# A change to a kernel

A Trainium2 kernel in raw Bass. Each change is traced through the code before it is run; then its result is given, and at the end why.

## The inputs

The reference program's inputs, by name, type and shape:

~~~text
x: float32 [1250, 1024]
src: int32 [20000]
dst: int32 [20000]
L0_gnn_W: float32 [4, 1024, 256]
L0_gnn_a_l: float32 [4, 256]
L0_gnn_a_r: float32 [4, 256]
L0_ffn_rail_maker: float32 [4, 64, 16, 16]
L0_ffn_rail_up_proj: float32 [4, 64, 64, 16]
L0_ffn_w_cproj: float32 [1024, 16384]
L1_gnn_W: float32 [1024, 1024]
L1_gnn_b: float32 [1024]
L1_ffn_w1s: float32 [1024, 256]
L1_ffn_w2s: float32 [1024, 256]
L1_ffn_w3s: float32 [256, 1024]
L1_ffn_W1: float32 [8, 1024, 256]
L1_ffn_W2: float32 [8, 1024, 256]
L1_ffn_W3: float32 [8, 256, 1024]
L1_ffn_Wg: float32 [1024, 8]
~~~

## The kernel

This version passes the check below. Parts that the changes do not touch are left out, as marked.

~~~python
from contextlib import ExitStack
import concourse.bass as bass
from concourse import mybir
F32 = mybir.dt.float32
F32R = mybir.dt.float32r
F16 = mybir.dt.float16
I32 = mybir.dt.int32
U16 = mybir.dt.uint16
ALU = mybir.AluOpType
ACT = mybir.ActivationFunctionType
AX = mybir.AxisListType
NODES = 1250
DIM = 1024
EDGES = 20000
HEADS = 4
P = 125
TILES = NODES // P
# ... lines 18 to 20 left out
HEAD_F = DIM // HEADS
KT = DIM // 128
BANK = 512
RAILS = 64
# ... lines 25 to 37 left out
XN_UP = 256.0
# ... lines 39 to 44 left out
PICKS = 16
GATE_DOWN = 28
OUT_DOWN = 2.0 ** (GATE_DOWN - 2 * W_UP) / XN_UP
class Core:
    spent = []
    def __init__(self, nc, ctx, stage):
        self.nc, self.ctx, self.stage = nc, ctx, stage
    def sb(self, name, shape, dt):
        return self.ctx.enter_context(self.nc.sbuf_tensor(f"{self.stage}_{name}", shape, dt))
    def ps(self, name, shape):
        return self.ctx.enter_context(self.nc.psum_tensor(f"{self.stage}_{name}", shape, F32))
    def sem(self, name):
        semaphore = self.nc.alloc_semaphore(f"{self.stage}_{name}")
        self.spent.append(semaphore)
        return semaphore
# ... lines 60 to 71 left out
def opening(nc, ident, room, counts, ct, cnt, deg, indeg, X_all, x, w, a_l, a_r, z_d, el, er, src, dst, maker, up, combs, scales, spare, eps):
    OCTETS = RAILS // 8
    LATE = 6
    X = X_all[0:P]
    with ExitStack() as ctx:
# ... lines 77 to 89 left out
        begin, before = c.sb("begin", [TILES, 1], F32), c.sb("before", [TILES, TILES], F32)
# ... lines 91 to 95 left out
        warm = c.sb("warm", [1, 1], F32)
        wz = c.sb("wz", [128, KT, DIM], F32)
        rows = c.sb("rows", [128, 2, DIM], F32)
        stat = c.sb("stat", [P, TILES, 2, 6], F32)
        mean_var, std, rstd = c.sb("mean_var", [P, TILES, 2], F32), c.sb("std", [P, TILES], F32), c.sb("rstd", [P, TILES], F32)
        xn = c.sb("xn", [P, DIM], F32)
# ... lines 102 to 110 left out
        lent = room[:, 0:2 * (4096 + 4096 + 512 + 2048)].bitcast(F32)
# ... lines 112 to 124 left out
        width_set, offset_out, warm_set = c.sem("width_set"), c.sem("offset_out"), c.sem("warm_set")
# ... lines 126 to 131 left out
        stat_set, std_set, rstd_set, xn_set = c.sem("stat_set"), c.sem("std_set"), c.sem("rstd_set"), c.sem("xn_set")
# ... lines 133 to 141 left out
        with nc.Block() as block:
# ... lines 143 to 198 left out
            def _(dve):
# ... lines 200 to 244 left out
                def stats(n, lo, hi):
# ... lines 246 to 250 left out
                    for t in range(lo, hi):
                        ag = nc.vector.bn_aggr(mean_var[:, t, :], stat[:, t, :, :])
# ... lines 253 to 257 left out
                def normalise(t):
                    if t >= 1:
                        dve.wait_ge(x_turned, t)
                    nc.vector.tensor_scalar(xn[:], X[:, t, :], mean_var[:, t, 0:1], rstd[:, t:t + 1],
                                            ALU.subtract, ALU.mult).then_inc(xn_set, 1)
# ... lines 263 to 345 left out
            def _(pe):
# ... lines 347 to 378 left out
                nc.tensor.transpose(ps_z[0:TILES, 1, 0:2 * GROUPS], ends_col[:, 0:1].broadcast_to((2 * GROUPS, TILES)),
                                    ident[0:2 * GROUPS, 0:2 * GROUPS]).then_inc(ends_out, 1)
# ... lines 381 to 415 left out
            def _(act):
                def root(n, lo, hi):
                    act.wait_ge(stat_set, 2 * n + 2)
                    nc.scalar.activation(std[:, lo:hi], mean_var[:, lo:hi, 1], ACT.Sqrt, bias=eps[:]).then_inc(std_set, 1)
# ... lines 420 to 427 left out
                def z_copy(t, half):
# ... lines 429 to 432 left out
                    nc.scalar.copy(z[:, half * BANK:(half + 1) * BANK], ps_z[:, half, :]).then_inc(z_set, 1)
                act.wait_ge(warm_set, 1)
# ... lines 435 to 445 left out
                for t in range(TILES):
# ... lines 447 to 464 left out
                    for a, b in ((0, 4), (4, 8), (8, TILES)):
                        cp = nc.scalar.copy(ct[:, a:b, t * P:(t + 1) * P], ps_t[0:P, a // 4, 0:(b - a) * P]
# ... lines 467 to 469 left out
                    if t + 1 < TILES:
                        x_copy(t + 1)
                    if t == 1:
# ... lines 473 to 479 stand in the diff
    DEEP = 4
    TAKE_LAG = 3
    BANKS = 8
    with ExitStack() as ctx:
        c = Core(nc, ctx, "att")
        row_a, row_b = c.sb("row_a", [P, HEADS, NODES], F32), c.sb("row_b", [P, HEADS, NODES], F32)
        zh = c.sb("zh", [P, HEADS, TILES, ZW], F32)
        max_el, top, peak = [c.sb(n, [P, TILES, HEADS], F32) for n in ("max_el", "top", "peak")]
        col_a, col_b, el_low = [c.sb(n, [P, TILES, HEADS], F32) for n in ("col_a", "col_b", "el_low")]
        root = c.sb("root", [P, TILES], F32)
        total, inv = c.sb("total", [P, BANKS], F32), c.sb("inv", [P, BANKS], F32)
        far = c.sb("far", [P, 1], F32)
        z_in = [c.sem(f"z_in{k}") for k in range(HEADS)]
        edgeless, maxed, cols_set = c.sem("edgeless"), c.sem("maxed"), c.sem("cols_set")
        rows_turned, rows_set, far_set = c.sem("rows_turned"), c.sem("rows_set"), c.sem("far_set")
        ones_set, root_set, dis_set = c.sem("ones_set"), c.sem("root_set"), c.sem("dis_set")
        with ExitStack() as inner:
            ci = Core(nc, inner, "rows")
            no_edge = [spare[k][0:P, 0:NODES] for k in range(2)]
            junk = [spare[k][0:P, NODES:NODES + NODES // 2].bitcast(mybir.dt.bfloat16) for k in range(2)]
            ps_row = [ci.ps(f"ps_row{k}", [128, 3, BANK]) for k in range(2)]
            with nc.Block() as block:
                @block.sync
                def _(sp):
                    for h in range(HEADS):
                        rows_to(sp, zh[:, h, :, 0:HEAD_F], z_d.rearrange("(t p) (h f) -> p h t f", p=P, h=HEADS)[:, h], z_in[h])
                @block.gpsimd
                def _(pool):
                    nc.gpsimd.memset(zh[:, :, :, HEAD_F:ZW], 1.0).then_inc(ones_set, 1)
                @block.vector
                def _(dve):
                    nc.vector.memset(far[:], -FAR).then_inc(far_set, 1)
                    nc.vector.tensor_scalar(el_low[:], el[:], SLOPE, None, ALU.mult)
                    for t in range(TILES):
                        dve.wait_ge(edgeless, t + 1)
                        for h in range(HEADS):
# ... lines 516 to 520 left out
                            nc.vector.tensor_tensor_reduce(junk[n % 2], row_a[:, h, :], no_edge[t % 2], 1.0, FAR,
                                                           ALU.subtract, ALU.max, max_el[:, t, h:h + 1]).then_inc(maxed, 1)
                    dve.wait_ge(maxed, HEADS * TILES)
                    nc.vector.tensor_tensor(top[:], max_el[:], er[:], ALU.add).then_inc(cols_set, 1)
# ... lines 525 to 527 left out
                    nc.vector.tensor_tensor(col_a[:], er[:], peak[:], ALU.subtract).then_inc(cols_set, 1)
                    nc.vector.scalar_tensor_tensor(col_b[:], er[:], SLOPE, peak[:], ALU.mult,
                                                   ALU.subtract).then_inc(cols_set, 1)
                    dve.wait_ge(root_set, 1)
                    nc.vector.reciprocal(dis[:], root[:]).then_inc(dis_set, 1)
                    dve.wait_ge(dis_set, 1)
                @block.scalar
                def _(act):
# ... lines 536 to 540 left out
                    def mask(t):
                        if t >= 2:
                            act.wait_ge(maxed, HEADS * (t - 1))
                        nc.scalar.activation(no_edge[t % 2], cnt[:, t, :], ACT.Relu, bias=far[:], scale=FAR).then_inc(edgeless, 1)
                    nc.scalar.activation(root[:], deg[:], ACT.Sqrt, bias=1.0).then_inc(root_set, 1)
# ... lines 546 to 551 left out
                    act.wait_ge(maxed, HEADS * TILES)
# ... lines 553 to 556 left out
                def _(pe):
                    def spread(n, col, h):
                        if n >= 2:
                            pe.wait_ge(rows_set, n - 1)
                        for t in range(TILES):
                            mm = nc.tensor.transpose(ps_row[n % 2][:, t // 4, (t % 4) * P:(t % 4 + 1) * P],
                                                     col[:, t, h:h + 1].broadcast_to((P, 128)), ident[0:P, 0:P])
                        mm.then_inc(rows_turned, 1)
                    for h in range(HEADS):
                        spread(h, el, h)
                    pe.wait_ge(cols_set, 4)
# ... lines 568 to 579 stand in the diff
        def bank(g, d):
            return (g * HALF_T + d) % BANKS
        with nc.Block() as block:
            @block.vector
            def _(dve):
                def argument(m):
# ... lines 586 to 589 left out
                    nc.vector.scalar_tensor_tensor(arg[m % 2], row_a[:, h, half * HALF:(half + 1) * HALF],
                                                   el[:, s, h:h + 1], low[m % 2], ALU.add, ALU.max).then_inc(arg_set, 1)
                def weigh(m):
                    h, half, s = body[m]
                    if m >= DEEP:
                        dve.wait_ge(used, m - DEEP + 1)
                    dve.wait_ge(exp_set, m + 1)
                    nc.vector.scalar_tensor_tensor(wt[m % DEEP], wexp[m % 2], 1.0,
                                                   ct[:, s, half * HALF:(half + 1) * HALF], ALU.min, ALU.mult).then_inc(wt_set, 1)
                def take(g):
                    h, half = g // 2, g % 2
                    dve.wait_ge(used, (g + 1) * TILES)
                    a = bank(g, 0)
                    runs = [(a, min(HALF_T, BANKS - a))]
                    if runs[0][1] < HALF_T:
                        runs.append((0, HALF_T - runs[0][1]))
                    for b, w in runs:
                        ins = nc.vector.tensor_scalar(total[:, b:b + w], ps_o[:, b:b + w, HEAD_F], 1e-30, None, ALU.max)
                    ins.then_inc(inv_step, 1)
                    dve.wait_ge(inv_step, 2 * g + 1)
                    for b, w in runs:
                        ins = nc.vector.reciprocal(inv[:, b:b + w], total[:, b:b + w])
                    ins.then_inc(inv_step, 1)
                    dve.wait_ge(inv_step, 2 * g + 2)
                    for d in range(HALF_T):
                        b = bank(g, d)
                        to = X[:, half * HALF_T + d, h * HEAD_F:(h + 1) * HEAD_F]
                        nc.vector.scalar_tensor_tensor(to, ps_o[:, b, 0:HEAD_F], inv[:, b:b + 1], to,
                                                       ALU.mult, ALU.add).then_inc(taken, 1)
                def pair_stats(g, d):
                    if d == 0:
                        dve.wait_ge(taken, HALF_T * (g + 1))
                    t, i = (g % 2) * HALF_T + d, g // 4
                    nc.vector.bn_stats(stat_parts[:, t, i, :], X[:, t, i * BANK:(i + 1) * BANK]).then_inc(parts_set, 1)
                for m in range(STEPS + 1):
# ... lines 625 to 628 left out
                    if m > TILES and (m - TAKE_LAG) % TILES == 0:
                        g = (m - TAKE_LAG) // TILES - 1
                        take(g)
                    for g in (2, 3, 6):
                        d = m - TAKE_LAG - (g + 1) * TILES - 1
                        if 0 <= d < HALF_T:
                            pair_stats(g, d)
                def layer_of(lo, hi):
                    for t in range(lo, hi):
                        ag = nc.vector.bn_aggr(mean_var[:, t, :], stat_parts[:, t, :, :])
# ... lines 639 to 652 stand in the diff
                    if m < STEPS:
                        h, half, s = body[m]
                        if m >= 2:
                            act.wait_ge(arg_set, m - 1)
                        nc.scalar.activation(low[m % 2], row_b[:, h, half * HALF:(half + 1) * HALF], ACT.Identity,
                                             bias=el_low[:, s, h:h + 1]).then_inc(low_set, 1)
                    if m >= 1:
                        k = m - 1
                        act.wait_ge(arg_set, k + 1)
                        if k >= 2:
# ... lines 663 to 671 stand in the diff
                for m, (h, half, s) in enumerate(body):
                    g = m // TILES
                    if half == 0 and s == 0:
                        pe.wait_ge(z_in[h], 32)
                    pe.wait_ge(wt_set, m + 1)
                    for d in range(HALF_T):
                        n = g * HALF_T + d
                        if s == 0 and n >= BANKS:
                            pe.wait_ge(taken, n - BANKS + 1)
# ... lines 681 to 687 stand in the diff
    HALF_T = TILES // 2
    WN = HALF_T * P
    UNITS = PAIRS // 2
# ... lines 691 to 703 left out
    END_AT = {"b12": (0, 1), "b11": (1, 1), "b22": (0, 0), "b21": (1, 0)}
    END_SCALE = (0, 0, 1, 1, 1, 1, 0, 0)
    A_TURN = (0, 1, 0, 1, 2, 3, 2, 3)
# ... lines 707 to 713 stand in the diff
        hid = [{n: c.sb(f"hid_{n}{k}", [128, HEADS, WN], F16) for n in ("hi", "lo")} for k in range(2)]
        acc = c.sb("acc", [128, 3, HALF_T, BANK], F32)
        acc1, acc6, acc7 = [acc[0:P, k] for k in range(3)]
        w = [{n: rooms[k][:, i * 1024:(i + 1) * 1024].bitcast(F16).rearrange("p (k d) -> p k d", k=K4)
              for i, n in enumerate(("hi", "lo"))} for k in range(2)]
        flat = [w_land[k][:].rearrange("p k d -> p (k d)") for k in range(2)]
# ... lines 720 to 726 stand in the diff
        bound, two = c.sb("bound", [128, 3], F32), c.sb("two", [128, 3], I32)
# ... lines 728 to 734 stand in the diff
        blank, summed, top_set, step, scale_set = [c.sem(n) for n in ("acc_blank", "w_summed", "w_top_set", "scale_step", "scale_set")]
        gelu_set = {n: c.sem(f"{n}_set") for n in BLOCK}
        h_sum, s_set, t_set = c.sem("h_sum"), c.sem("s_set"), c.sem("t_set")
        a_hi_set, a_lo_set, w_hi_set, w_lo_set = [c.sem(n) for n in ("a_hi_set", "a_lo_set", "w_hi_set", "w_lo_set")]
        acc_sum, acc_used, joined = c.sem("acc_sum"), c.sem("acc_used"), c.sem("joined")
        parts_set, layer_set, std_set, new_rstd = c.sem("parts_set"), c.sem("layer_set"), c.sem("std_set"), c.sem("new_rstd")
        early_room = [combs[n][:].rearrange("p o h f -> p (o h f)").bitcast(F32) for n in ("hi", "lo")]
        late_room = [raw[n][:].rearrange("p h f -> p (h f)") for n in ("a21", "a22")]
        next_land = [r[:, k * DIM:(k + 1) * DIM] for r in early_room + late_room for k in range(2)]
        next_part = {n: w_land[k][:].rearrange("p k d -> p (k d)").bitcast(F16).rearrange("p (k d) -> p k d", k=KT)
# ... lines 745 to 747 left out
        limit, limit_two = c.sb("limit", [128, 1], F32), c.sb("limit_two", [128, 1], I32)
        next_in, row_in = [c.sem(f"next_in{k}") for k in range(KT)], c.sem("row_in")
        next_blank, next_peaks_set, next_tops_set, next_step = [c.sem(n) for n in ("next_blank", "next_peaks_set", "next_tops_set", "next_step")]
# ... lines 751 to 757 stand in the diff
            return tile.rearrange("p (a b) f -> p a b f", a=2)
        def goal(q, a, b):
            half, cols = ((None, None), (None, None), (1, 1), (None, None), (1, 0), (0, 1), (0, 0))[q]
            if half is None:
                return (acc1, acc7, None, acc6)[q][:, a:b, :]
            return X[:, half * HALF_T + a:half * HALF_T + b, cols * BANK:(cols + 1) * BANK]
        def quarter_of(half, cols):
            return X[:, half * HALF_T:(half + 1) * HALF_T, cols * BANK:(cols + 1) * BANK]
# ... lines 766 to 772 left out
        with nc.Block() as block:
            @block.sync
            def _(sp):
                def w_load(name, u, at=AT):
                    ahead, cols = at[name]
                    row_at = (2 * u + ahead) * 128
                    rows = slice(row_at, row_at + 128)
                    sp.dma_start(b_of[name], cproj.rearrange("(k r) d -> r k d", k=K4)[rows, :, cols * BANK:(cols + 1) * BANK])\
                      .then_inc(w_in[name], 16)
                def x_store(t):
                    sp.wait_ge(xt_hi_set, t + 1)
                    sp.dma_start(xt_d[0, :, t], stage[t % STAGES]["hi"].rearrange("p o f -> p (o f)")).then_inc(stored[t % STAGES], 16)
                    sp.wait_ge(xt_lo_set, t + 1)
                    sp.dma_start(xt_d[1, :, t], stage[t % STAGES]["lo"].rearrange("p o f -> p (o f)")).then_inc(stored[t % STAGES], 16)
                def comb_load(b, octet, quarter, done=None):
                    rows = slice(quarter * 32, quarter * 32 + 32)
# ... lines 789 to 792 left out
                def x_half(half, done):
                    for q in range(4):
                        sp.dma_start(xs[0][32 * q:32 * q + 32, half * WN:(half + 1) * WN].rearrange("p (t f) -> p t f", t=HALF_T),
                                     xt_d[q % 2, 0:32, half * HALF_T:(half + 1) * HALF_T, 0:P]).then_inc(done, 16)
                def x_load(b, octet, quarter):
                    for q in range(4):
                        sp.dma_start(xs[b][32 * q:32 * q + 32, :].rearrange("p (t f) -> p t f", t=TILES),
                                     xt_d[q % 2, quarter * 32:quarter * 32 + 32, :, octet * P:(octet + 1) * P]).then_inc(xs_in[b], 16)
                def next_load(lo, hi):
                    for k in range(lo, hi):
                        sp.dma_start(next_land[k], w_next[k * 128:(k + 1) * 128, :]).then_inc(next_in[k], 16)
# ... lines 804 to 818 left out
                sp.dma_start(row[:], bias.partition_broadcast(128)).then_inc(row_in, 16)
# ... lines 820 to 851 left out
            def _(pool):
# ... lines 853 to 861 left out
                pool.wait_ge(xt_turned, TILES)
# ... lines 863 to 875 left out
            def _(act):
                def x_hi(t):
                    act.wait_ge(xt_turned, t + 1)
                    if t >= STAGES:
                        act.wait_ge(stored[t % STAGES], 32)
                    nc.scalar.copy(by_four(stage[t % STAGES]["hi"]), turned(t)).then_inc(xt_hi_set, 1)
                def w_sum(name, u, spent, free):
# ... lines 883 to 889 left out
                    nc.scalar.activation(junk, b_of[name], ACT.Abs, accum_out=sums[:, k:k + 1]).then_inc(summed, 1)
                def gelu(name, j, before, room, junk_of):
# ... lines 892 to 897 left out
                    if hi - lo == 2:
                        source = ps[:, 5 + bank:7 + bank, 0:2 * W].rearrange("p a (h f) -> p a h f", h=2)
                        to = raw[name][:, :, lo * P:hi * P].rearrange("p (a h) f -> p a h f", a=2)
                    else:
                        source = ps[:, 5 + bank, 0:HEADS * P].rearrange("p (h f) -> p h f", h=HEADS)
                        to = raw[name][:, :, lo * P:hi * P]
                    nc.scalar.activation(to, source, ACT.Gelu, scale=scales["gelu"][:, 0:1]).then_inc(gelu_set[name], 1)
                def a_hi(u, q, b, piece):
# ... lines 906 to 912 left out
                    nc.scalar.activation(hid[(q + b) % 2]["hi"][:, :, PIECES[piece]], raw[SOURCE_A[q]][:, :, PIECES[piece]], ACT.Copy,
                                         scale=scales["hidden"][:, 0:1]).then_inc(a_hi_set, 1)
# ... lines 915 to 928 left out
                def end_a_hi(p):
                    n, turn = 7 * END + p, 7 * END + A_TURN[p]
                    for piece in range(2):
# ... lines 932 to 934 left out
                        nc.scalar.activation(hid[(p + 1) % 2]["hi"][:, :, PIECES[piece]], raw[END_A[p]][:, :, PIECES[piece]],
                                             ACT.Copy, scale=scales["hidden"][:, 0:1]).then_inc(a_hi_set, 1)
# ... lines 937 to 944 left out
                def next_hi(lo, hi):
                    act.wait_ge(next_scale_set, 1)
                    act.wait_ge(w_lo_set, 7 * END + 6)
# ... lines 948 to 957 stand in the diff
                        w_sum("b11", 0, "a12", None)
                    if t == 7:
                        w_sum("b22", 0, "a12", None)
# ... lines 961 to 1018 left out
                act.wait_ge(layer_set, 1)
                nc.scalar.activation(std[:, HALF_T:TILES], mean_var[:, HALF_T:TILES, 1], ACT.Sqrt, bias=eps[:]).then_inc(std_set, 1)
            @block.vector
            def _(dve):
# ... lines 1023 to 1034 stand in the diff
                    nc.vector.tensor_tensor(by_four(stage[t % STAGES]["lo"]), turned(t), by_four(stage[t % STAGES]["hi"]),
                                            ALU.subtract).then_inc(xt_lo_set, 1)
                def scale_of(k, u):
                    dve.wait_ge(top_set, 4 * u + k + 2)
                    if k == 0:
                        nc.vector.tensor_scalar(bound[:, 0:1], tops[:, 1:2], TINY, None, ALU.add).then_inc(step, 1)
                    elif k == 1:
                        nc.vector.scalar_tensor_tensor(bound[:, 1:2], tops[:, 0:1], bound[:, 0:1], tops[:, 2:3], ALU.add,
                                                       ALU.add).then_inc(step, 1)
                    else:
                        nc.vector.tensor_tensor(bound[:, 2:3], bound[:, 1:2], tops[:, 3:4], ALU.add).then_inc(step, 1)
                    dve.wait_ge(step, 6 * u + 2 * k + 1)
                    nc.vector.tensor_scalar(two[:, k:k + 1], bound[:, k:k + 1].bitcast(I32), EXPONENT, None, ALU.bitwise_and)\
                        .then_inc(step, 1)
                    dve.wait_ge(step, 6 * u + 2 * k + 2)
                    nc.vector.tensor_scalar(out_scale[:, k:k + 1], two[:, k:k + 1].bitcast(F32), scales["out"][:, 0:1], None, ALU.mult)
                    nc.vector.tensor_scalar(w_scale[:, k:k + 1], two[:, k:k + 1], -1.0, float(INVERT + (W_UP << 23)), ALU.mult,
                                            ALU.add).then_inc(scale_set, 1)
# ... lines 1053 to 1063 left out
                def end_a_lo(p):
                    part, turn = hid[(p + 1) % 2], 7 * END + A_TURN[p]
                    for piece in range(2):
                        dve.wait_ge(a_hi_set, 2 * turn + piece + 1)
                        nc.vector.scalar_tensor_tensor(part["lo"][:, :, PIECES[piece]], raw[END_A[p]][:, :, PIECES[piece]],
                                                       scales["hidden"][:, 0:1], part["hi"][:, :, PIECES[piece]],
                                                       ALU.mult, ALU.subtract).then_inc(a_lo_set, 1)
                def end_w_lo(p):
                    part, k = w[(p + 1) % 2], END_SCALE[p]
                    dve.wait_ge(w_hi_set, 7 * END + W_TURN[p] + 1)
                    nc.vector.scalar_tensor_tensor(part["lo"], b_of[END_W[p]], w_scale[:, k:k + 1].bitcast(F32), part["hi"],
                                                   ALU.mult, ALU.subtract).then_inc(w_lo_set, 1)
                def end_take(p, a, b):
# ... lines 1077 to 1079 left out
                    to = X[:, half * HALF_T + a:half * HALF_T + b, cols * BANK:(cols + 1) * BANK]
                    nc.vector.scalar_tensor_tensor(to, ps[0:P, a:b, :], out_scale[0:P, k:k + 1], to, ALU.mult,
                                                   ALU.add).then_inc(acc_used, 1)
                def join(to, extra, done):
                    if done:
                        dve.wait_ge(joined, done)
                    nc.vector.tensor_tensor(to, to, extra, ALU.add).then_inc(joined, 1)
                def a_lo(u, q, b, piece):
# ... lines 1088 to 1090 left out
                    nc.vector.scalar_tensor_tensor(part["lo"][:, :, PIECES[piece]], raw[SOURCE_A[q]][:, :, PIECES[piece]],
                                                   scales["hidden"][:, 0:1], part["hi"][:, :, PIECES[piece]],
                                                   ALU.mult, ALU.subtract).then_inc(a_lo_set, 1)
                def w_lo(u, q, b):
# ... lines 1095 to 1097 left out
                    nc.vector.scalar_tensor_tensor(part["lo"], b_of[SOURCE_W[q]], w_scale[:, k:k + 1].bitcast(F32), part["hi"],
                                                   ALU.mult, ALU.subtract).then_inc(w_lo_set, 1)
                def s3(u):
                    dve.wait_ge(gelu_set["a21"], 3 * u + 3)
                    dve.wait_ge(a_lo_set, 14 * u + 4)
                    nc.vector.tensor_tensor(raw["a11"][:], raw["a11"][:], raw["a21"][:], ALU.subtract).then_inc(s_set, 1)
# ... lines 1104 to 1107 left out
                def s2(u):
                    dve.wait_ge(a_lo_set, 14 * u + 6)
                    nc.vector.tensor_tensor(raw["a11"][:], raw["a22"][:], raw["a11"][:], ALU.subtract).then_inc(s_set, 1)
                def s4(u):
                    dve.wait_ge(gelu_set["a12"], 3 * u + 3)
                    dve.wait_ge(a_lo_set, 14 * u + 10)
                    nc.vector.tensor_tensor(raw["a11"][:], raw["a12"][:], raw["a11"][:], ALU.subtract).then_inc(s_set, 1)
                def t3(u):
# ... lines 1116 to 1118 left out
                    nc.vector.tensor_tensor(b_of["b22"], b_of["b22"], b_of["b12"], ALU.subtract).then_inc(t_set, 1)
                def t1(u):
                    dve.wait_ge(t_set, 4 * u + 1)
                    nc.vector.tensor_tensor(b_of["b12"], b_of["b12"], b_of["b11"], ALU.subtract).then_inc(t_set, 1)
# ... lines 1123 to 1126 left out
                def t4(u):
                    dve.wait_ge(w_in["b21"], 16 * u + 16)
                    dve.wait_ge(w_lo_set, 7 * u + 4)
                    nc.vector.tensor_tensor(b_of["b11"], b_of["b21"], b_of["b11"], ALU.subtract).then_inc(t_set, 1)
                def take(u, q, a, b):
                    n, k = 7 * u + q, SCALE[q]
                    dve.wait_ge(acc_sum, 5 * n + b + 10)
                    to = goal(q, a, b)
                    nc.vector.scalar_tensor_tensor(to, ps[0:P, a:b, :], out_scale[0:P, k:k + 1], to, ALU.mult,
                                                   ALU.add).then_inc(acc_used, 1)
# ... lines 1137 to 1145 left out
                def next_scale_of():
# ... lines 1147 to 1161 left out
                    nc.vector.tensor_scalar(next_scales["h_up"][:], limit_two[:], -1.0, float(INVERT + (H_UP << 23)), ALU.mult, ALU.add)
                    nc.vector.tensor_scalar(next_scales["h_down"][:], limit_two[:].bitcast(F32), 2.0 ** -H_UP, None, ALU.mult)
                def next_lo(lo, hi):
                    for k in range(lo, hi):
                        dve.wait_ge(next_hi_set, k + 1)
                        nc.vector.scalar_tensor_tensor(next_part["lo"][:, k, :], next_land[k],
                                                       next_scales["w_up"][:, 0:1].bitcast(F32), next_part["hi"][:, k, :],
                                                       ALU.mult, ALU.subtract).then_inc(next_lo_set, 1)
                def parts_of(t, half):
                    nc.vector.bn_stats(stat_parts[:, t, half, :], X[:, t, half * BANK:(half + 1) * BANK]).then_inc(parts_set, 1)
                def layer_of(lo, hi):
                    for t in range(lo, hi):
# ... lines 1174 to 1194 stand in the diff
                dve.wait_ge(blank, 1)
                def body(u, b, left):
                    for q in range(7):
# ... lines 1198 to 1270 left out
                dve.wait_ge(parts_set, TILES)
# ... lines 1272 to 1281 left out
                dve.wait_ge(std_set, 1)
                nc.vector.reciprocal(rstd[:, HALF_T:TILES], std[:, HALF_T:TILES]).then_inc(new_rstd, 1)
# ... lines 1284 to 1292 left out
                parts_of(4, 1)
                dve.wait_ge(parts_set, 2 * TILES)
            @block.tensor
# ... lines 1296 to 1309 stand in the diff
                    bank, lo, hi = PARTS[j]
                    wide = (hi - lo) * P
                    if j == 2:
# ... lines 1313 to 1315 left out
                    for h in range(HEADS):
                        at = 5 + bank + (h // 2 if hi - lo == 2 else 0)
                        col = (h % 2) * wide if hi - lo == 2 else h * wide
                        mm = nc.tensor.matmul(ps[:, at, col:col + wide], cm[pair][:, h, :],
# ... lines 1320 to 1356 left out
                pe.wait_ge(xt_lo_set, TILES)
# ... lines 1358 to 1398 left out
def graph_layer(nc, X, mean_var, rstd, ident, w_land, w_part, row, scales, counts, dis, indeg, combs, stat_parts, std, eps,
                own, own_scales, Wg, w1s, w2s, w3s):
    RING = 3
    HALF_T = TILES // 2
    ORDER = list(range(HALF_T, TILES)) + list(range(HALF_T))
    with ExitStack() as ctx:
        c = Core(nc, ctx, "graph")
        xn = [c.sb(f"xn{k}", [P, DIM], F32) for k in range(2)]
        xt = [{n: c.sb(f"xt_{n}{k}", [128, KT, P], F16) for n in ("hi", "lo")} for k in range(2)]
        mixed = c.sb("mixed", [P, 2, BANK], F32)
        cnt = [c.sb(f"cnt{k}", [P, TILES, P], U16) for k in range(RING)]
# ... lines 1410 to 1423 left out
        rstd_up = c.sb("rstd_up", [P, TILES], F32)
# ... lines 1425 to 1440 left out
        rstd_set = c.sem("rstd_set")
        xn_set, turned, xt_hi_set, xt_lo_set = c.sem("xn_set"), c.sem("xt_turned"), c.sem("xt_hi_set"), c.sem("xt_lo_set")
# ... lines 1443 to 1446 left out
        parts_set, layer_set, std_set, new_rstd = c.sem("parts_set"), c.sem("layer_set"), c.sem("std_set"), c.sem("new_rstd")
        late_layer, late_std, late_rstd = c.sem("late_layer"), c.sem("late_std"), c.sem("late_rstd")
# ... lines 1449 to 1456 left out
        with nc.Block() as block:
# ... lines 1458 to 1541 left out
            def _(dve):
                def normalise(t):
                    if t >= 2:
                        dve.wait_ge(turned, t - 1)
                    at = ORDER[t]
                    nc.vector.tensor_scalar(xn[t % 2][:], X[:, at, :], mean_var[:, at, 0:1], rstd_up[:, at:at + 1],
                                            ALU.subtract, ALU.mult).then_inc(xn_set, 1)
                def x_lo(t):
                    dve.wait_ge(xt_hi_set, t + 1)
                    for a in range(2):
                        sub = nc.vector.tensor_tensor(xt[t % 2]["lo"][:, 4 * a:4 * a + 4, :], ps_x[a][:, :, 0:P],
                                                      xt[t % 2]["hi"][:, 4 * a:4 * a + 4, :], ALU.subtract)
                    sub.then_inc(xt_lo_set, 1)
# ... lines 1555 to 1577 left out
                def large_rows():
                    dve.wait_ge(large_sum, 1)
                    sums = ps_z[2][0:PICKS, BANK:BANK + 1]
# ... lines 1581 to 1621 left out
                for t in range(HALF_T):
                    ag = nc.vector.bn_aggr(mean_var[:, t, :], stat_parts[:, t, :, :])
# ... lines 1624 to 1767 left out
def experts(nc, X, mean_var, rstd, ident, own_w1g, own_w2, own_w3, own_scales, W1, W2, W3, xn_d, out):
    TE = [P, TILES, EXPERTS]
    RING = 3
    XN = 3
    with ExitStack() as ctx:
# ... lines 1773 to 1775 left out
        xn = [c.sb(f"xn{k}", [P, DIM], F32) for k in range(XN)]
# ... lines 1777 to 1815 left out
        xt_lo_set, gt_lo_set = c.sem("xt_lo_set"), c.sem("gt_lo_set")
        up_in, down_in = [c.sem(f"up_in{k}") for k in range(RING)], [c.sem(f"down_in{k}") for k in range(RING)]
        xn_set, xn_stored = c.sem("xn_set"), [c.sem(f"xn_stored{k}") for k in range(XN)]
# ... lines 1819 to 1828 left out
        with nc.Block() as block:
# ... lines 1830 to 1943 left out
            def _(dve):
# ... lines 1945 to 1951 left out
                def normalise(t):
                    if t >= XN:
                        dve.wait_ge(turned, 2 * (t - XN) + 2)
                        dve.wait_ge(xn_stored[t % XN], 32 * (t // XN))
                    nc.vector.tensor_scalar(xn[t % XN][:], X[:, t, :], mean_var[:, t, 0:1], rstd[:, t:t + 1],
                                            ALU.subtract, ALU.mult).then_inc(xn_set, 1)
# ... lines 1958 to 1970 left out
                def x_lo(u):
                    for h in range(2):
                        dve.wait_ge(xt_set, 2 * u + h + 1)
                        nc.vector.scalar_tensor_tensor(own_xt[u % 2]["lo"][:, 4 * h:4 * h + 4, :], ps_t[h][:, :, 0:P], XN_UP,
                                                       own_xt[u % 2]["hi"][:, 4 * h:4 * h + 4, :], ALU.mult,
                                                       ALU.subtract).then_inc(xt_lo_set, 1)
# ... lines 1977 to 2169 left out
def program(nc, out, x, src, dst, W0, a_l, a_r, maker, up, cproj, W1g, b1g, w1s, w2s, w3s, W1, W2, W3, Wg):
# ... lines 2171 to 2174 left out
    z_d = scratch("z_d", (NODES, DIM))
    xn_d = scratch("xn_d", (NODES, DIM))
    xt_d = scratch("xt_d", (2, 128, TILES, RAILS // 8 * P), F16)
    with ExitStack() as ctx:
        keep = Core(nc, ctx, "keep")
        X_all = keep.sb("X", [128, TILES, DIM], F32)
        X = X_all[0:P]
        ident = keep.sb("ident", [128, 128], F32)
        mean_var, rstd = keep.sb("mean_var", [P, TILES, 2], F32), keep.sb("rstd", [P, TILES], F32)
        el, er = keep.sb("el", [P, TILES, HEADS], F32), keep.sb("er", [P, TILES, HEADS], F32)
# ... lines 2185 to 2190 stand in the diff
        comb_hi = keep.sb("comb_hi", [128, RAILS // 8, HEADS, 128], F16)
        part_of = [room[:].bitcast(F16) for room in spare]
        shared_w1 = {n: part_of[0][:, i * KT * (INTER + EXPERTS):(i + 1) * KT * (INTER + EXPERTS)].rearrange("p (k f) -> p k f", k=KT)
# ... lines 2194 to 2196 left out
        shared_w3 = {n: comb_hi[:].rearrange("p o h f -> p (o h f)")[:, i * 2 * DIM:(i + 1) * 2 * DIM].rearrange("p (k d) -> p k d", k=2)
# ... lines 2198 to 2200 left out
        own_scales = {n: keep.sb(f"own_{n}", [128, 1], F32) for n in ("gelu", "gate", "out")}
        early = ctx.enter_context(ExitStack())
        c = Core(nc, early, "early")
        combs = {"hi": comb_hi, "lo": c.sb("comb_lo", [128, RAILS // 8, HEADS, 128], F16)}
        with ExitStack() as counting:
            c = Core(nc, counting, "counts")
# ... lines 2207 to 2213 stand in the diff
        w_part = {n: w_land[k][:].rearrange("p k d -> p (k d)").bitcast(F16).rearrange("p (k d) -> p k d", k=KT)
# ... lines 2215 to 2221 stand in the diff
        recycle(nc)
        experts(nc, X, mean_var, rstd, ident, shared_w1, shared_w2, shared_w3, own_scales, W1, W2, W3, xn_d, out)
def kernel(x, src, dst, L0_gnn_W, L0_gnn_a_l, L0_gnn_a_r, L0_ffn_rail_maker, L0_ffn_rail_up_proj, L0_ffn_w_cproj,
# ... lines 2225 to 2252 left out
~~~

## The check

Each version is built for the chip and then run in the instruction-level simulator with its race detector on. The run must end, and the outputs must be finite and agree with the reference within bounds. A version can fail by a data race, a semaphore race, a deadlock, NaN or inf, wrong values, a read of memory that it has not written, or a refusal by the build. The simulator fills memory that was never written with NaN and refuses most reads of bytes that still belong to an earlier tile.

## Change 1, to the kernel above

~~~diff
--- before.py
+++ after.py
@@ -473,7 +473,7 @@
                         act.wait_ge(scale_step, 3)
                         nc.scalar.activation(combs["hi"][:].rearrange("p o h f -> p (o h f)"), comb.rearrange("p o f -> p (o f)"),
                                              ACT.Copy, scale=up_scale[:, 0:1].bitcast(F32)).then_inc(hi_set, 1)
-def attention(nc, X, ident, ct, cnt, z_d, el, er, deg, dis, stat_parts, spare, mean_var, std, rstd, eps):
+def attention(nc, X, ident, ct, cnt, z_d, el, er, deg, dis, stat_parts, spare, mean_var, std, rstd, rstd_up, eps):
     HALF_T = TILES // 2
     HALF = HALF_T * P
     ZW = HEAD_F + 1
@@ -568,12 +568,14 @@
                     for h in range(HEADS):
                         spread(HEADS + 2 * h, col_a, h)
                         spread(HEADS + 2 * h + 1, col_b, h)
-        spare = cnt[:].rearrange("p t d -> p (t d)").bitcast(F32)
-        pieces = [spare[:, k * HALF:(k + 1) * HALF] for k in range(6 + DEEP)]
+        cells = cnt[:].rearrange("p t d -> p (t d)").bitcast(F32)
+        pieces = [cells[:, k * HALF:(k + 1) * HALF] for k in range(6 + DEEP)]
         low, arg, wexp, wt = pieces[0:2], pieces[2:4], pieces[4:6], pieces[6:6 + DEEP]
         low_set, arg_set, exp_set, wt_set = c.sem("low_set"), c.sem("arg_set"), c.sem("exp_set"), c.sem("wt_set")
         used, taken, inv_step = c.sem("wt_used"), c.sem("att_taken"), c.sem("inv_step")
         parts_set, layer_set, std_set, rstd_set = c.sem("parts_set"), c.sem("layer_set"), c.sem("std_set"), c.sem("rstd_set")
+        xn = [spare[1][0:P, k * DIM:(k + 1) * DIM] for k in range(2)]
+        xn_set = c.sem("xn_set")
         ps_o = c.ps("ps_o", [P, BANKS, BANK])
         body = [(h, half, s) for h in range(HEADS) for half in range(2) for s in range(TILES)]
         STEPS = len(body)
@@ -639,14 +641,15 @@
                     ag.then_inc(layer_set, 1)
                 dve.wait_ge(parts_set, 3 * HALF_T)
                 layer_of(0, HALF_T)
-                take(7)
-                for d in range(HALF_T):
-                    pair_stats(7, d)
-                dve.wait_ge(parts_set, 4 * HALF_T)
-                layer_of(HALF_T, TILES)
                 dve.wait_ge(std_set, 1)
-                nc.vector.reciprocal(rstd[:], std[:]).then_inc(rstd_set, 1)
+                nc.vector.reciprocal(rstd[:, 0:HALF_T], std[:, 0:HALF_T]).then_inc(rstd_set, 1)
                 dve.wait_ge(rstd_set, 1)
+                nc.vector.tensor_scalar(rstd_up[:, 0:HALF_T], rstd[:, 0:HALF_T], XN_UP, None, ALU.mult).then_inc(rstd_set, 1)
+                dve.wait_ge(rstd_set, 2)
+                for t in range(2):
+                    nc.vector.tensor_scalar(xn[t], X[:, t, :], mean_var[:, t, 0:1], rstd_up[:, t:t + 1],
+                                            ALU.subtract, ALU.mult).then_inc(xn_set, 1)
+                dve.wait_ge(xn_set, 2)
             @block.scalar
             def _(act):
                 for m in range(STEPS + 1):
@@ -663,9 +666,7 @@
                             act.wait_ge(wt_set, k - 1)
                         nc.scalar.activation(wexp[k % 2], arg[k % 2], ACT.Exp).then_inc(exp_set, 1)
                 act.wait_ge(layer_set, 1)
-                nc.scalar.activation(std[:, 0:HALF_T], mean_var[:, 0:HALF_T, 1], ACT.Sqrt, bias=eps[:])
-                act.wait_ge(layer_set, 2)
-                nc.scalar.activation(std[:, HALF_T:TILES], mean_var[:, HALF_T:TILES, 1], ACT.Sqrt, bias=eps[:]).then_inc(std_set, 1)
+                nc.scalar.activation(std[:, 0:HALF_T], mean_var[:, 0:HALF_T, 1], ACT.Sqrt, bias=eps[:]).then_inc(std_set, 1)
             @block.tensor
             def _(pe):
                 pe.wait_ge(ones_set, 1)
@@ -681,7 +682,7 @@
                         mm = nc.tensor.matmul(ps_o[:, bank(g, d), 0:ZW], wt[m % DEEP][:, d * P:(d + 1) * P],
                                               zh[:, h, s, :], start=(s == 0), stop=(s == TILES - 1))
                     mm.then_inc(used, 1)
-def rails(nc, X, mean_var, rstd, ident, combs, scales, cproj, stat_parts, w_land, row, next_scales, w_next, bias, std, eps, rooms, xt_d):
+def rails(nc, X, mean_var, rstd, rstd_up, ident, combs, scales, cproj, stat_parts, w_land, row, next_scales, w_next, bias, std, eps, rooms, xt_d):
     W = 2 * P
     K4 = HEADS
     OCTETS = RAILS // 8
@@ -707,7 +708,7 @@
     W_TURN = (0, 1, 2, 3, 2, 3, 4, 5)
     with ExitStack() as ctx:
         c = Core(nc, ctx, "rails")
-        rstd_up = c.sb("rstd_up", [P, TILES], F32)
+        total, inv = c.sb("total", [P, HALF_T], F32), c.sb("inv", [P, HALF_T], F32)
         xs = [c.sb(f"xs{k}", [128, NODES], F16) for k in range(2)]
         cm = [c.sb(f"cm{k}", [128, HEADS, 128], F16) for k in range(2)]
         raw = {n: c.sb(f"raw_{n}", [128, HEADS, WN], F32) for n in BLOCK}
@@ -720,7 +721,7 @@
         b_of = {n: flat[i // 2][:, (i % 2) * 2048:(i % 2 + 1) * 2048].rearrange("p (k d) -> p k d", k=K4)
                 for i, n in enumerate(("b11", "b12", "b22", "b21"))}
         lent = acc[:].rearrange("p a t d -> p (a t d)")
-        xn = [lent[0:P, k * DIM:(k + 1) * DIM] for k in range(2)]
+        xn = [rooms[1][0:P, k * DIM:(k + 1) * DIM] for k in range(2)] + [lent[0:P, 0:DIM]]
         stage = [{n: lent[:, 2 * DIM + (2 * k + i) * 500:2 * DIM + (2 * k + i + 1) * 500].bitcast(F16)
                   .rearrange("p (o f) -> p o f", o=OCTETS) for i, n in enumerate(("hi", "lo"))} for k in range(STAGES)]
         sums, tops = c.sb("sums", [128, 4], F32), c.sb("tops", [128, 4], F32)
@@ -728,7 +729,9 @@
         w_scale, out_scale = c.sb("w_scale", [128, 3], I32), c.sb("out_scale", [128, 3], F32)
         warm, warm_set = c.sb("warm", [128, 1], F32), c.sem("warm_set")
         ps = c.ps("ps", [128, 8, BANK])
-        rstd_set, xn_set, xt_turned, xt_hi_set, xt_lo_set = [c.sem(n) for n in ("rstd_set", "xn_set", "xt_turned", "xt_hi_set", "xt_lo_set")]
+        inv_step, taken, late_parts = c.sem("inv_step"), c.sem("att_taken"), c.sem("late_parts")
+        late_layer, late_std, late_rstd = c.sem("late_layer"), c.sem("late_std"), c.sem("late_rstd")
+        xn_set, xt_turned, xt_hi_set, xt_lo_set = [c.sem(n) for n in ("xn_set", "xt_turned", "xt_hi_set", "xt_lo_set")]
         xs_in, w_in = [c.sem(f"xs_in{k}") for k in range(2)], {n: c.sem(f"{n}_in") for n in AT}
         first_in = c.sem("first_in")
         stored = [c.sem(f"xt_stored{k}") for k in range(STAGES)]
@@ -751,7 +754,7 @@
         next_scale_set, next_hi_set, next_lo_set = c.sem("next_scale_set"), c.sem("next_hi_set"), c.sem("next_lo_set")
         act_tick, pool_tick = c.sem("act_tick"), c.sem("pool_tick")
         def turn_bank(t):
-            return 2 * (t % 4) if t < HALF_T else 2 * ((t - HALF_T) % 2)
+            return 2 * t if t < 4 else 2 * (t % 2)
         def turned(t):
             return ps[:, turn_bank(t):turn_bank(t) + 2, 0:4 * P].rearrange("p a (b f) -> p a b f", f=P)
         def by_four(tile):
@@ -948,10 +951,13 @@
                     for k in range(lo, hi):
                         nc.scalar.activation(next_part["hi"][:, k, :], next_land[k], ACT.Copy,
                                              scale=next_scales["w_up"][:, 0:1].bitcast(F32)).then_inc(next_hi_set, 1)
-                act.wait_ge(warm_set, 1)
-                nc.scalar.activation(warm[:], warm[:], ACT.Gelu)
                 for t in range(TILES - 1):
                     x_hi(t)
+                    if t == 4:
+                        act.wait_ge(late_layer, 1)
+                        nc.scalar.activation(std[:, HALF_T:TILES], mean_var[:, HALF_T:TILES, 1], ACT.Sqrt, bias=eps[:]).then_inc(late_std, 1)
+                        act.wait_ge(warm_set, 1)
+                        nc.scalar.activation(warm[:], warm[:], ACT.Gelu)
                     if t == 3:
                         w_sum("b12", 0, "a12", None)
                     if t == 5:
@@ -1023,12 +1029,34 @@
                 dve.sem_inc(a_lo_set, 2)
                 dve.sem_inc(acc_used, 3)
                 nc.vector.memset(warm[:], 0.0).then_inc(warm_set, 1)
-                nc.vector.tensor_scalar(rstd_up[:], rstd[:], XN_UP, None, ALU.mult).then_inc(rstd_set, 1)
-                dve.wait_ge(rstd_set, 1)
+                def attention_out():
+                    sums = ps[0:P, 3:8, :]
+                    nc.vector.tensor_scalar(total[:], sums[:, :, HEAD_F], 1e-30, None, ALU.max).then_inc(inv_step, 1)
+                    dve.wait_ge(inv_step, 1)
+                    nc.vector.reciprocal(inv[:], total[:]).then_inc(inv_step, 1)
+                    dve.wait_ge(inv_step, 2)
+                    for d in range(HALF_T):
+                        to = X[:, HALF_T + d, (HEADS - 1) * HEAD_F:HEADS * HEAD_F]
+                        nc.vector.scalar_tensor_tensor(to, sums[:, d, 0:HEAD_F], inv[:, d:d + 1], to, ALU.mult, ALU.add).then_inc(taken, 1)
+                def late_stats():
+                    dve.wait_ge(taken, HALF_T)
+                    for t in range(HALF_T, TILES):
+                        nc.vector.bn_stats(stat_parts[:, t, 1, :], X[:, t, BANK:2 * BANK]).then_inc(late_parts, 1)
+                def late_layer_of():
+                    dve.wait_ge(late_parts, HALF_T)
+                    for t in range(HALF_T, TILES):
+                        ag = nc.vector.bn_aggr(mean_var[:, t, :], stat_parts[:, t, :, :])
+                    ag.then_inc(late_layer, 1)
+                def late_rstd_of():
+                    dve.wait_ge(late_std, 1)
+                    nc.vector.reciprocal(rstd[:, HALF_T:TILES], std[:, HALF_T:TILES]).then_inc(late_rstd, 1)
+                    dve.wait_ge(late_rstd, 1)
+                    nc.vector.tensor_scalar(rstd_up[:, HALF_T:TILES], rstd[:, HALF_T:TILES], XN_UP, None, ALU.mult).then_inc(late_rstd, 1)
+                    dve.wait_ge(late_rstd, 2)
                 def normalise(t):
-                    if t >= 2:
-                        dve.wait_ge(xt_turned, t - 1)
-                    nc.vector.tensor_scalar(xn[t % 2], X[:, t, :], mean_var[:, t, 0:1], rstd_up[:, t:t + 1],
+                    if t >= 3:
+                        dve.wait_ge(xt_turned, t - 2)
+                    nc.vector.tensor_scalar(xn[t % 3], X[:, t, :], mean_var[:, t, 0:1], rstd_up[:, t:t + 1],
                                             ALU.subtract, ALU.mult).then_inc(xn_set, 1)
                 def x_lo(t):
                     dve.wait_ge(xt_hi_set, t + 1)
@@ -1174,21 +1202,35 @@
                         ag = nc.vector.bn_aggr(mean_var[:, t, :], stat_parts[:, t, :, :])
                     ag.then_inc(layer_set, 1)
                 nc.vector.memset(next_peaks[:], 0.0).then_inc(next_blank, 1)
-                normalise(0)
-                normalise(1)
-                for t in range(TILES - 1):
-                    x_lo(t)
-                    if t + 2 < TILES:
-                        normalise(t + 2)
-                    if t == 7:
-                        scale_of(0, 0)
+                attention_out()
+                normalise(2)
+                x_lo(0)
+                normalise(3)
+                x_lo(1)
+                late_stats()
+                normalise(4)
+                x_lo(2)
+                late_layer_of()
+                x_lo(3)
+                late_rstd_of()
+                normalise(5)
+                normalise(6)
+                x_lo(4)
+                normalise(7)
+                x_lo(5)
+                normalise(8)
+                x_lo(6)
+                normalise(9)
+                x_lo(7)
+                scale_of(0, 0)
+                x_lo(8)
                 w_lo(0, 0, 0)
                 x_lo(TILES - 1)
                 a_lo(0, 0, 0, 0)
                 t3(0)
                 a_lo(0, 0, 0, 1)
                 scale_of(1, 0)
-                dve.wait_ge(xn_set, TILES)
+                dve.wait_ge(xn_set, TILES - 2)
                 nc.vector.tensor_tensor(quarter_of(0, 1), quarter_of(0, 1), quarter_of(1, 1), ALU.subtract)
                 w_lo(0, 1, 0)
                 s3(0)
@@ -1296,14 +1338,17 @@
             def _(pe):
                 pe.sem_inc(acc_sum, 10)
                 def turn(t):
-                    pe.wait_ge(xn_set, t + 1)
-                    if t == 4:
-                        pe.wait_ge(xt_lo_set, 1)
-                    if t >= HALF_T:
-                        pe.wait_ge(xt_lo_set, max(HALF_T, t - 1))
+                    if t >= 2:
+                        pe.wait_ge(xn_set, t - 1)
+                    if t == 1:
+                        pe.wait_ge(taken, HALF_T)
+                    if 4 <= t <= 5:
+                        pe.wait_ge(xt_lo_set, t - 3)
+                    if t >= 6:
+                        pe.wait_ge(xt_lo_set, t - 1)
                     for k in range(KT):
                         mm = nc.tensor.transpose(ps[:, turn_bank(t) + k // 4, (k % 4) * P:(k % 4 + 1) * P],
-                                                 xn[t % 2][:, k * 128:(k + 1) * 128], ident[0:P, 0:P])
+                                                 xn[t % 3][:, k * 128:(k + 1) * 128], ident[0:P, 0:P])
                     mm.then_inc(xt_turned, 1)
                 def hidden(name, j, before, turns):
                     pair, half = BLOCK[name]
@@ -2185,6 +2230,7 @@
         dis = keep.sb("dis", [P, TILES], F32)
         stat_parts = keep.sb("stat_parts", [P, TILES, 2, 6], F32)
         scales = {n: keep.sb(f"scale_{n}", [128, 1], F32) for n in ("gelu", "hidden", "out")}
+        rstd_up = keep.sb("rstd_up", [P, TILES], F32)
         deg, indeg = keep.sb("deg", [P, TILES], F32), keep.sb("indeg", [P, TILES], F32)
         std, eps = keep.sb("std", [P, TILES], F32), keep.sb("eps", [P, 1], F32)
         spare = [keep.sb("own_w1g", [128, KT * (INTER + EXPERTS)], F32), keep.sb("own_w2", [128, KT * INTER], F32)]
@@ -2207,7 +2253,7 @@
             room = c.sb("room", [128, 2 * TILES * NODES], U16)
             ct, cnt = [room[0:P, k * TILES * NODES:(k + 1) * TILES * NODES].rearrange("p (t d) -> p t d", t=TILES) for k in range(2)]
             opening(nc, ident, room, counts, ct, cnt, deg, indeg, X_all, x, W0, a_l, a_r, z_d, el, er, src, dst, maker, up, combs, scales, spare, eps)
-            attention(nc, X, ident, ct, cnt, z_d, el, er, deg, dis, stat_parts, spare, mean_var, std, rstd, eps)
+            attention(nc, X, ident, ct, cnt, z_d, el, er, deg, dis, stat_parts, spare, mean_var, std, rstd, rstd_up, eps)
         recycle(nc)
         c = Core(nc, early, "carried")
         w_land = [c.sb(f"w_land{k}", [128, HEADS, DIM], F32) for k in range(2)]
@@ -2215,7 +2261,7 @@
                   for k, n in enumerate(("hi", "lo"))}
         row = c.sb("row", [128, DIM], F32)
         next_scales = {n: c.sb(n, [128, 1], I32 if n.endswith("up") else F32) for n in ("w_up", "w_down", "h_up", "h_down")}
-        rails(nc, X, mean_var, rstd, ident, combs, scales, cproj, stat_parts, w_land, row, next_scales, W1g, b1g, std, eps, spare, xt_d)
+        rails(nc, X, mean_var, rstd, rstd_up, ident, combs, scales, cproj, stat_parts, w_land, row, next_scales, W1g, b1g, std, eps, spare, xt_d)
         graph_layer(nc, X, mean_var, rstd, ident, w_land, w_part, row, next_scales, counts, dis, indeg, combs, stat_parts, std, eps,
                     own, own_scales, Wg, w1s, w2s, w3s)
         early.close()
~~~

### Trace

1. Hunks in diff order.
 - `attention` gains the argument `rstd_up`. The view of `cnt` is renamed from `spare` to `cells`, and two `xn` views of `spare[1]` and a semaphore `xn_set` appear.
 - The vector tail loses `take(7)`, `pair_stats(7, d)` and the second `layer_of`. It gains half a `rstd`, half a `rstd_up` and two normalised tiles. The scalar tail keeps only the first-half Sqrt.
 - `rails` takes `rstd_up`, adds `total`, `inv` and six semaphores, and drops `rstd_set`. Its `xn` becomes three buffers, and `turn_bank` changes.
 - The scalar loop gains a late Sqrt, and the Gelu warm-up moves. The vector queue gets `attention_out`, `late_stats`, `late_layer_of` and `late_rstd_of` in an unrolled order. The waits in `turn` change.
 - `program` allocates `rstd_up` under `keep` and passes it on.

2. PSUM handover. In `attention`, `bank(g, d)` is `(5g + d) % 8`. For g=7 this gives 35..39 mod 8 = 3,4,5,6,7 with no wrap. `attention_out` reads `ps[0:P, 3:8, :]`, so d=0..4 line up. Both `ps_o` and `ps` have eight 512-word banks, which is all of PSUM per the Trainium skill's PSUM page, so both start at bank 0 and the addresses agree. Column `HEAD_F` holds the sum, as in `take`. The target `X[:, 5+d, 768:1024]` equals the old h=3, half=1 target. No printed instruction writes banks 3..7 between the two; `recycle` is left out.

3. Does anything order the last matmuls before that read? `used` reaches 80. `take(6)` waits for 70, and `weigh(79)` waits for 79-4+1 = 76. Increments 77..80 now have no printed wait, since `take(7)` held the wait for 80. What remains is the end of `nc.Block()` and then `recycle(nc)`. An all-engine barrier is described as drain plus wait on every engine, and a drain waits for the engine to go idle, which the Trainium skill's PSUM page calls the sound standalone barrier. If the block end is such a barrier, the matmuls, their reads of `wt` and the `used` increments all precede the `rails` read and any clear. The block-end code and `recycle` are not printed. This stays the main residual risk, for a data race or a semaphore race.

4. Remaining counts in the `attention` tail. `take(6)` runs at m=73, so `taken` ends at 35. `pair_stats(6, 0)` runs at m=74 and waits for 35; d=4 is at m=78, inside m≤80. `parts_set` receives 15, matching `3 * HALF_T`. `layer_of` runs once, so `layer_set` is 1 and the scalar wait is 1. `std_set` 1, `rstd_set` 1 then 2 and `xn_set` 2 are all waited. Every same-engine read after write has its wait: `rstd`, then `rstd_up`, then `xn`. Closed.

5. Room for `xn` in `spare[1]`. It is `[128, KT*INTER]`. `rails` cuts `rooms[k]` up to word 2048 for `w`, so words 0..2047 exist. In the first `attention` block that storage held `no_edge` and `junk`, whose last use precedes `maxed` 40, which DVE itself waits for. Closed.

6. `xn` in `rails`: buffers 0 and 1 are the same words of `rooms[1]`; buffer 2 is `lent[0:P, 0:DIM]`, below `stage`, which begins at word 2·DIM. `normalise(2)` writes buffer 2 without needing a wait. `normalise(3)` waits for `xt_turned` 1, `normalise(5)` for 3 and `normalise(9)` for 7: always tile t-3. `turn(2)` waits for `xn_set` 1 and `turn(9)` for 8, and eight increments arrive. The wait `TILES - 2` = 8 before X is altered agrees. Turns 0 and 1 rest on the waited `xn_set` 2 in `attention`.

7. Does `w[1]`, which is all of `rooms[1]`, overwrite `xn[0]` or `xn[1]` too early? `w_lo(0, 0, 0)` comes before `x_lo(9)`, but q+b even is taken to select `w[0]`, as the `hid[(q + b) % 2]` pattern suggests. `w_lo(0, 1, 0)` follows `x_lo(9)`, hence follows `xt_turned` 10. The writer of the first `hi` in `w[1]` is in left-out lines. Pool prints `pool.wait_ge(xt_turned, TILES)`, but the position of that `hi` write is unseen. Nothing printed shows an overlap.

8. Banks in `turn`. Tiles 0..3 take 0-1, 2-3, 4-5, 6-7; tiles 4..9 alternate 0-1 and 2-3.
 - `turn(0)` touches no attention bank. `turn(1)` waits for `taken` 5, so bank 3 has been read, and turns 2 and 3 follow on PE.
 - `turn(4)` waits for `xt_lo_set` 1 (tile 0), and `turn(5)` for 2 (tile 1).
 - `turn(6)` waits for 5 (tile 4), `turn(7)` for 6 (tile 5), and `turn(9)` for 8 (tile 7).
 - `x_lo(t)` itself waits for `x_hi(t)`, so both readers are finished and no bank is shared with PE. While `attention_out` reads banks 3..7, scalar reads only 0 and 1. `hidden` uses 5..7; its calls are left out, but its input needs tiles that have been stored, hence tiles 2 and 3 already read.

9. Deadlock over `late_std`. DVE reaches `late_rstd_of` after `normalise(4)` and `x_lo(3)`. Scalar must finish `x_hi(4)`, which needs `turn(4)`: `xn_set` 3 (from tile 4) and `xt_lo_set` 1, both already given. Scalar waits `stored` once at 32 per slot, so ten tiles imply at least five stages, and `x_hi(4)` has no store wait. `late_layer` is set before `x_lo(3)`. `warm_set` comes early on DVE. Afterwards `x_lo(4)` releases `turn(6)`, `normalise(9)` needs `turn(6)`, and `x_lo(7)` needs `turn(7)` with `xn_set` 6 and `xt_lo_set` 6. `scale_of(0, 0)` still follows `x_lo(7)` and needs the sums at t=3 and t=5. No cycle.

10. Late statistics. `stat_parts[:, 5..9, 0]` comes from g=3 and was waited; index 1 is written by `late_stats` after `taken` 5, over columns 512..1023, as g=7 gave (i=1). `late_parts` 5, `late_layer` 1, `late_std` 1 and `late_rstd` 1 and 2 are all waited. `normalise(5)` follows, reading finished `mean_var` and `rstd_up`. Tiles 2..4 use columns set in `attention`.

11. Legality. The new `scalar_tensor_tensor` has one PSUM tensor input and SBUF others starting at partition 0, as in the old `take`. `total` and `inv` are SBUF. Semaphore names carry the stage prefix, so `late_std` in `rails` and `graph` differ. Space grows by 40 bytes for `keep`, and by another 40 less the moved 40 in `rails`; the total cannot be formed.

12. Weighing. All banks, counts and buffer turns close. The riskiest new access is `attention_out` reading banks 3..7 after matmuls whose `used` increments are unwaited; it closes through the drain at the end of the block together with `turn(1)`'s `pe.wait_ge(taken, HALF_T)` on the other side. If the block end did not drain, the failure would be a data race or a semaphore race. The forecast is a pass.

Verdict before the run: it passes the check (chance of passing: 77 in 100).

### Result

The version read memory that it had not written, or went out of bounds.

~~~text
RuntimeError: Attempt to read data for psum tensor rails_ps (id: 7) accessed memory that's potentially conflicting with
  - att_ps_o (line 55, 
~~~

## Trying a fix

The message, cut after `(line 55,`, names `rails_ps` (id 7) as the tensor read and `att_ps_o` as the owner of its bytes. In `attention`, `ps_o = c.ps("ps_o", [P, BANKS, BANK])` receives g=7's sums in banks 3..7. Removing `take(7)` leaves them unread. `rails` then allocates another tensor, `ps`, and the added `sums = ps[0:P, 3:8, :]` reads before `rails` has written there. Equal addresses do not transfer ownership. One repair is one tensor, allocated after `ps_row` is released and alive through `rails`; allocating it before `opening` would likely crowd that stage's banks. The same handover perhaps lacks a wait, unless the block end drains: `weigh(79)` reaches only `used` 76, while g=7 ends at 80. Waiting for `STEPS` orders it in either case. `spare[1]`, `X` and `rstd_up` already keep single tensors.

~~~diff
--- before.py
+++ after.py
@@ -474,5 +474,5 @@
                         nc.scalar.activation(combs["hi"][:].rearrange("p o h f -> p (o h f)"), comb.rearrange("p o f -> p (o f)"),
                                              ACT.Copy, scale=up_scale[:, 0:1].bitcast(F32)).then_inc(hi_set, 1)
-def attention(nc, X, ident, ct, cnt, z_d, el, er, deg, dis, stat_parts, spare, mean_var, std, rstd, rstd_up, eps):
+def attention(nc, X, ident, ct, cnt, z_d, el, er, deg, dis, stat_parts, spare, mean_var, std, rstd, rstd_up, eps, held):
     HALF_T = TILES // 2
     HALF = HALF_T * P
@@ -577,5 +577,6 @@
         xn = [spare[1][0:P, k * DIM:(k + 1) * DIM] for k in range(2)]
         xn_set = c.sem("xn_set")
-        ps_o = c.ps("ps_o", [P, BANKS, BANK])
+        ps = held.ps("ps", [128, BANKS, BANK])
+        ps_o = ps[0:P]
         body = [(h, half, s) for h in range(HEADS) for half in range(2) for s in range(TILES)]
         STEPS = len(body)
@@ -651,4 +652,5 @@
                                             ALU.subtract, ALU.mult).then_inc(xn_set, 1)
                 dve.wait_ge(xn_set, 2)
+                dve.wait_ge(used, STEPS)
             @block.scalar
             def _(act):
@@ -683,5 +685,6 @@
                                               zh[:, h, s, :], start=(s == 0), stop=(s == TILES - 1))
                     mm.then_inc(used, 1)
-def rails(nc, X, mean_var, rstd, rstd_up, ident, combs, scales, cproj, stat_parts, w_land, row, next_scales, w_next, bias, std, eps, rooms, xt_d):
+    return ps
+def rails(nc, X, mean_var, rstd, rstd_up, ident, combs, scales, cproj, stat_parts, w_land, row, next_scales, w_next, bias, std, eps, rooms, xt_d, ps):
     W = 2 * P
     K4 = HEADS
@@ -729,5 +732,4 @@
         w_scale, out_scale = c.sb("w_scale", [128, 3], I32), c.sb("out_scale", [128, 3], F32)
         warm, warm_set = c.sb("warm", [128, 1], F32), c.sem("warm_set")
-        ps = c.ps("ps", [128, 8, BANK])
         inv_step, taken, late_parts = c.sem("inv_step"), c.sem("att_taken"), c.sem("late_parts")
         late_layer, late_std, late_rstd = c.sem("late_layer"), c.sem("late_std"), c.sem("late_rstd")
@@ -2247,4 +2249,6 @@
         own_scales = {n: keep.sb(f"own_{n}", [128, 1], F32) for n in ("gelu", "gate", "out")}
         early = ctx.enter_context(ExitStack())
+        banks = ctx.enter_context(ExitStack())
+        held = Core(nc, banks, "held")
         c = Core(nc, early, "early")
         combs = {"hi": comb_hi, "lo": c.sb("comb_lo", [128, RAILS // 8, HEADS, 128], F16)}
@@ -2254,5 +2258,5 @@
             ct, cnt = [room[0:P, k * TILES * NODES:(k + 1) * TILES * NODES].rearrange("p (t d) -> p t d", t=TILES) for k in range(2)]
             opening(nc, ident, room, counts, ct, cnt, deg, indeg, X_all, x, W0, a_l, a_r, z_d, el, er, src, dst, maker, up, combs, scales, spare, eps)
-            attention(nc, X, ident, ct, cnt, z_d, el, er, deg, dis, stat_parts, spare, mean_var, std, rstd, rstd_up, eps)
+            ps = attention(nc, X, ident, ct, cnt, z_d, el, er, deg, dis, stat_parts, spare, mean_var, std, rstd, rstd_up, eps, held)
         recycle(nc)
         c = Core(nc, early, "carried")
@@ -2262,5 +2266,6 @@
         row = c.sb("row", [128, DIM], F32)
         next_scales = {n: c.sb(n, [128, 1], I32 if n.endswith("up") else F32) for n in ("w_up", "w_down", "h_up", "h_down")}
-        rails(nc, X, mean_var, rstd, rstd_up, ident, combs, scales, cproj, stat_parts, w_land, row, next_scales, W1g, b1g, std, eps, spare, xt_d)
+        rails(nc, X, mean_var, rstd, rstd_up, ident, combs, scales, cproj, stat_parts, w_land, row, next_scales, W1g, b1g, std, eps, spare, xt_d, ps)
+        banks.close()
         graph_layer(nc, X, mean_var, rstd, ident, w_land, w_part, row, next_scales, counts, dis, indeg, combs, stat_parts, std, eps,
                     own, own_scales, Wg, w1s, w2s, w3s)
~~~

Writer and reader now share one eight-bank tensor, and `banks.close()` frees it before `graph_layer` allocates. `used` reaches `STEPS` = 80, so the added wait can be met and every sum is complete. The new risk is release order: SBUF tensors entered earlier close while this PSUM tensor stays open. A hidden second fault could lie in the unseen writer of `hi` in `w[1]`, which overlaps `xn`. A pass is still the likelier outcome. Chance of passing: 76 in 100.

The patched version passed the check.

The pass confirms that one tensor, written in `attention` and read in `rails`, clears the refusal, and that the release order builds. The printed matmuls and reads stay as they were, so this quiets an ownership check (not run on a chip). `dve.wait_ge(used, STEPS)` adds order: the block end and `recycle` are not printed, so "lacks a wait" is a guess, as is the crowding of `opening`.

## Why change 1 failed

The rule comes from the stated check: most reads of bytes that still belong to an earlier tile are refused, and equal addresses give no ownership. Before the change `take(7)` read the last sums in `attention` through `ps_o`, the tensor that the matmuls wrote, and `rails` used its `ps` only for its own results.

On a chip (not run) only the checker objects: by the Trainium skill's PSUM page nothing resets PSUM data within a process, and for g=7 the banks are 3 to 7 under either name.

The trace in hindsight. Step 2 stopped short. Its finding that "both start at bank 0 and the addresses agree" is true, but it does not complete the handover. The step never asked under which tensor the bytes had been written, although the check says that the simulator "refuses most reads of bytes that still belong to an earlier tile". The two printed allocations showed the refusal before the run.

Steps 3 and 12 picked the right access but weighed only matmul completion, naming a data race or a semaphore race as the alternative, so step 12's claim that the access closes was false. The patched version adds a wait for `used` 80, so its pass does not settle whether the block end alone orders those matmuls.

Steps 4, 6 and 8 recount correctly.

To carry over. When a change moves the reading of a result in PSUM or SBUF past the point where its tensor is released, check that the bytes are written and read through one tensor or views of it; most reads through a fresh tensor over the same bytes are refused by this checker until those bytes are written under its own name.
